# First version of a two-layer graph kernel in raw Bass: 8-head masked attention, residual and layernorm, then a gated GAT/GCN layer, residual and layernorm, with hand-written semaphores

A Trainium2 kernel in raw Bass, reviewed for correctness before it was run.

## The reference

~~~python
import numpy as np
import jax
import jax.numpy as jnp
def _softmax(x, axis=-1):
    return jax.nn.softmax(x, axis=axis)
def _gelu(x):
    return jax.nn.gelu(x, approximate=True)
def _silu(x):
    return jax.nn.silu(x)
def _sigmoid(x):
    return jax.nn.sigmoid(x)
def _layernorm(x, axis=-1, eps=1e-05):
    m = jnp.mean(x, axis=axis, keepdims=True)
    v = jnp.var(x, axis=axis, keepdims=True)
    return (x - m) / jnp.sqrt(v + eps)
def _scatter_add(tgt, idx, src, axis=0):
    return tgt.at[idx].add(src)
def _segment_sum(src, seg, n):
    return jax.ops.segment_sum(src, seg, n)
kernel_name = 'mk_adj_resnorm_d2_adj_r2_4d058d'
def setup_inputs(seed: int=0):
    np.random.seed(seed)
    _w = jnp.asarray
    def _rec_inputs():
        import jax
        import jax.numpy as jnp
        _gk = jax.random.key(seed)
        x = -0.0005207 + 1.001 * jax.random.normal(jax.random.fold_in(_gk, 1), (3327, 256), jnp.float32)
        _a = jax.random.bernoulli(jax.random.fold_in(_gk, 2), 0.00120228, (3327, 3327))
        _af = _a.astype(jnp.float32)
        adj = _af
        return (x, adj)
    x, adj = _rec_inputs()
    def _L0_gnn_setup():
        import jax, jax.numpy as jnp
        import numpy as np
        N = 2048
        INPUT_DIM = 256
        KEY_DIM = 64
        OUT_DIM = 256
        N_HEADS = 8
        IDENTITY_BIAS = 0.01
        MASK_VAL = 1e+16
        def _xavier(key, shape, gain=np.sqrt(2.0)):
            std = gain * np.sqrt(2.0 / (shape[-2] + shape[-1]))
            return jax.random.normal(key, shape, dtype=jnp.float32) * np.float32(std)
        key = jax.random.key(seed)
        kx, ka, kk, kq, kv, ko = jax.random.split(key, 6)
        node_matrix = jax.random.normal(kx, (N, INPUT_DIM), dtype=jnp.float32)
        adjacency_matrix = jax.random.bernoulli(ka, 0.01, (N, N)).astype(jnp.float32)
        Wks = _xavier(kk, (N_HEADS, INPUT_DIM, KEY_DIM))
        Wqs = _xavier(kq, (N_HEADS, INPUT_DIM, KEY_DIM))
        Wvs = _xavier(kv, (N_HEADS, INPUT_DIM, KEY_DIM))
        Wo = _xavier(ko, (N_HEADS, KEY_DIM, OUT_DIM))
        return {'node_matrix': node_matrix, 'adjacency_matrix': adjacency_matrix, 'Wks': Wks, 'Wqs': Wqs, 'Wvs': Wvs, 'Wo': Wo}
    _L0_gnn_all = _L0_gnn_setup()
    _L0_gnn_in = {k: v for k, v in _L0_gnn_all.items() if k in ('Wks', 'Wqs', 'Wvs', 'Wo')}
    del _L0_gnn_all
    def _L1_gnn_setup():
        import jax, jax.numpy as jnp
        import numpy as np
        N = 3072
        D_IN = 256
        D_OUT = 256
        DENSITY = 0.005
        key = jax.random.key(seed)
        ks = jax.random.split(key, 12)
        x = jax.random.normal(ks[0], (N, D_IN), dtype=jnp.float32)
        adj_a = (jax.random.uniform(ks[1], (N, N)) < DENSITY).astype(jnp.float32)
        adj_b = (jax.random.uniform(ks[2], (N, N)) < DENSITY).astype(jnp.float32)
        W_sa = jax.random.normal(ks[3], (D_IN, D_OUT), dtype=jnp.float32) * (1.414 / np.sqrt(D_IN + D_OUT))
        a_sa = jax.random.normal(ks[4], (1, 2 * D_OUT), dtype=jnp.float32) * (1.414 / np.sqrt(1 + 2 * D_OUT))
        stdv = 1.0 / np.sqrt(D_OUT)
        W_gcnb = jax.random.uniform(ks[5], (D_IN, D_OUT), minval=-stdv, maxval=stdv, dtype=jnp.float32)
        b_gcnb = jax.random.uniform(ks[6], (D_OUT,), minval=-stdv, maxval=stdv, dtype=jnp.float32)
        s = 1.0 / np.sqrt(2 * D_IN)
        Wa = jax.random.uniform(ks[7], (1, 2 * D_IN), minval=-s, maxval=s, dtype=jnp.float32)
        ba = jax.random.uniform(ks[8], (1,), minval=-s, maxval=s, dtype=jnp.float32)
        Wb = jax.random.uniform(ks[9], (1, 2 * D_IN), minval=-s, maxval=s, dtype=jnp.float32)
        bb = jax.random.uniform(ks[10], (1,), minval=-s, maxval=s, dtype=jnp.float32)
        return {'x': x, 'adj_a': adj_a, 'adj_b': adj_b, 'W_sa': W_sa, 'a_sa': a_sa, 'W_gcnb': W_gcnb, 'b_gcnb': b_gcnb, 'Wa': Wa, 'ba': ba, 'Wb': Wb, 'bb': bb}
    _L1_gnn_all = _L1_gnn_setup()
    _L1_gnn_in = {k: v for k, v in _L1_gnn_all.items() if k in ('W_sa', 'a_sa', 'W_gcnb', 'b_gcnb', 'Wa', 'ba', 'Wb', 'bb')}
    del _L1_gnn_all
    return {'x': x, 'adj': adj, 'L0_gnn_Wks': _L0_gnn_in['Wks'], 'L0_gnn_Wqs': _L0_gnn_in['Wqs'], 'L0_gnn_Wvs': _L0_gnn_in['Wvs'], 'L0_gnn_Wo': _L0_gnn_in['Wo'], 'L1_gnn_W_sa': _L1_gnn_in['W_sa'], 'L1_gnn_a_sa': _L1_gnn_in['a_sa'], 'L1_gnn_W_gcnb': _L1_gnn_in['W_gcnb'], 'L1_gnn_b_gcnb': _L1_gnn_in['b_gcnb'], 'L1_gnn_Wa': _L1_gnn_in['Wa'], 'L1_gnn_ba': _L1_gnn_in['ba'], 'L1_gnn_Wb': _L1_gnn_in['Wb'], 'L1_gnn_bb': _L1_gnn_in['bb']}
def reference(x, adj, L0_gnn_Wks, L0_gnn_Wqs, L0_gnn_Wvs, L0_gnn_Wo, L1_gnn_W_sa, L1_gnn_a_sa, L1_gnn_W_gcnb, L1_gnn_b_gcnb, L1_gnn_Wa, L1_gnn_ba, L1_gnn_Wb, L1_gnn_bb):
    import jax
    import jax.numpy as jnp
    def _L0_gnn_ref(node_matrix, adjacency_matrix, Wks, Wqs, Wvs, Wo):
        import jax, jax.numpy as jnp
        import numpy as np
        N = 2048
        INPUT_DIM = 256
        KEY_DIM = 64
        OUT_DIM = 256
        N_HEADS = 8
        IDENTITY_BIAS = 0.01
        MASK_VAL = 1e+16
        def _xavier(key, shape, gain=np.sqrt(2.0)):
            std = gain * np.sqrt(2.0 / (shape[-2] + shape[-1]))
            return jax.random.normal(key, shape, dtype=jnp.float32) * np.float32(std)
        n = node_matrix.shape[0]
        kd = Wks.shape[-1]
        eye = jnp.eye(n, dtype=node_matrix.dtype)
        adj = jnp.maximum(adjacency_matrix, eye)
        q = jnp.einsum('nd,hdk->hnk', node_matrix, Wqs)
        k = jnp.einsum('nd,hdk->hnk', node_matrix, Wks)
        v = jnp.einsum('nd,hdk->hnk', node_matrix, Wvs)
        scores = jnp.einsum('hqk,hmk->hqm', q, k) * kd ** (-0.5)
        scores = scores + IDENTITY_BIAS * eye - MASK_VAL * (1.0 - adj)
        att = jax.nn.softmax(scores, axis=-1)
        return jnp.einsum('hqm,hmk,hko->qo', att, v, Wo)
    def _L1_gnn_ref(x, adj_a, adj_b, W_sa, a_sa, W_gcnb, b_gcnb, Wa, ba, Wb, bb):
        import jax, jax.numpy as jnp
        import numpy as np
        N = 3072
        D_IN = 256
        D_OUT = 256
        DENSITY = 0.005
        type_sum_a = adj_a @ x
        type_sum_b = adj_b @ x
        attn_a = jax.nn.sigmoid(jnp.concatenate([type_sum_a, x], axis=1) @ Wa.T + ba)
        attn_b = jax.nn.sigmoid(jnp.concatenate([type_sum_b, x], axis=1) @ Wb.T + bb)
        h = x @ W_sa
        Hd = h.shape[1]
        s_left = h @ a_sa[0, :Hd]
        s_right = h @ a_sa[0, Hd:]
        scores = s_left[:, None] + s_right[None, :]
        e = jnp.where(adj_a != 0, jnp.exp(-jax.nn.leaky_relu(scores, 0.01)), 0.0)
        attn = e / (jnp.sum(e, axis=1, keepdims=True) + 1e-05)
        x_a = attn @ h
        x_b = adj_b @ (x @ W_gcnb) + b_gcnb
        return jax.nn.sigmoid(attn_a * x_a + attn_b * x_b)
    x = _layernorm(x + _L0_gnn_ref(x, adj, L0_gnn_Wks, L0_gnn_Wqs, L0_gnn_Wvs, L0_gnn_Wo), axis=-1)
    x = _layernorm(x + _L1_gnn_ref(x, adj, adj, L1_gnn_W_sa, L1_gnn_a_sa, L1_gnn_W_gcnb, L1_gnn_b_gcnb, L1_gnn_Wa, L1_gnn_ba, L1_gnn_Wb, L1_gnn_bb), axis=-1)
    return x
_drawn_inputs = setup_inputs
def setup_inputs(seed=0):
    import zlib
    import numpy as np
    out = dict(_drawn_inputs(seed))
    spreads = {}
    factors = {'L1_gnn_b_gcnb': 8.0}
    for name, (base, spread) in spreads.items():
        noise = np.random.default_rng([zlib.crc32(name.encode()), seed]).standard_normal(out[name].shape)
        drawn = base * np.exp(spread * noise) if base else spread * noise
        out[name] = jnp.asarray(drawn.astype(out[name].dtype))
    for name, factor in factors.items():
        out[name] = (out[name] * factor).astype(out[name].dtype)
    return out
~~~

## The kernel

A first version; none has passed the check yet.

The kernel pads the 3327 nodes to 26 tiles of 128 rows and keeps the node features, Q/K/V and score rows on chip. The first layer works on head pairs: it projects Q, K and V, adds an adjacency bias prepared on GpSimd, takes the softmax, transposes the probabilities through PSUM and accumulates the output projection into the resident features. The second layer folds the attention vectors into per-node coefficients, aggregates with the adjacency and with the edge weights, and applies the gates and sigmoid. All five engines run their own instruction streams, ordered by counted semaphores, with the eight PSUM banks reused between the phases.

~~~python
from contextlib import ExitStack
import concourse.bass as bass
from concourse import mybir
F32 = mybir.dt.float32
ALU = mybir.AluOpType
ACT = mybir.ActivationFunctionType
AX_X = mybir.AxisListType.X
P = 128
BIG = 1e16
def adj_resnorm(nc, x, xT, adj, Wq, Wk, Wv, Wo, W_sa, W_saT, a_sa, W_gcn, b_gcn, Wab, bab, out):
    NP, D = x.shape
    NT = NP // P
    HK = Wq.shape[1]
    KD = 64
    NHP = HK // P
    DC = D // P
    NCH = 8
    CW = NP // NCH
    GROUPS = [4, 3, 3, 3, 4, 3, 3, 3]
    START = [sum(GROUPS[:g]) for g in range(8)]
    assert sum(GROUPS) == NT and NT % 2 == 0 and CW <= 512
    PROJ = 3 * NCH
    PER_HP = PROJ + NT * 2 * NCH
    EPS = 1e-5
    NORM0 = 3 * NT + 1
    HEAD1 = NORM0 + 5
    STEPS = 12
    LAST = HEAD1 + NT * STEPS + NORM0
    with ExitStack() as ctx:
        def sb(name, shape):
            return ctx.enter_context(nc.sbuf_tensor(name, shape, F32))
        def pb(name, shape):
            return ctx.enter_context(nc.psum_tensor(name, shape, F32))
        def sem(name):
            return ctx.enter_context(nc.semaphore(name))
        ident = sb("ident", [P, P])
        not_eye = sb("not_eye", [P, P])
        eye_bias = sb("eye_bias", [P, P])
        xs = sb("xs", [P, NT, D])
        big = sb("big", [P, 2 * NP])
        xTs = big[:, :].rearrange("p (c n) -> p c n", c=DC)
        wpair = sb("wpair", [P, 3, DC, P])
        wo_s = sb("wo_s", [P, D])
        QK = sb("QK", [P, 2 * NP])
        QT, KT = QK[:, 0:NP], QK[:, NP:2 * NP]
        V = sb("V", [P, NT, P])
        SR = V[:].rearrange("p t m -> p (t m)")
        qtile = sb("qtile", [P, P])
        bias = [sb(f"bias{u}", [P, NP]) for u in range(2)]
        prob = [sb(f"prob{h}", [P, NP]) for h in range(2)]
        PT = [sb(f"PT{h}", [P, NP]) for h in range(2)]
        negmax = sb("negmax", [P, 2])
        rowmax = sb("rowmax", [P, 2])
        rowsum = sb("rowsum", [P, 2])
        rinv = sb("rinv", [P, 2])
        oT = sb("oT", [P, P])
        stats = sb("stats", [P, NT, 6])
        mv = sb("mv", [P, NT, 2])
        std = sb("std", [P, NT])
        rstd = sb("rstd", [P, NT])
        wsa = sb("wsa", [P, DC, D])
        wsaT = sb("wsaT", [P, DC, D])
        asa = sb("asa", [P, DC, 2])
        wgcn = sb("wgcn", [P, DC, D])
        wab = sb("wab", [P, 2 * DC, 2])
        bab_b = sb("bab_b", [P, 2])
        bg_b = sb("bg_b", [P, D])
        coef = sb("coef", [P, DC, 4])
        ones = sb("ones", [P, P])
        wr_b = sb("wr_b", [P, DC, P])
        node = sb("node", [P, NT, 4])
        zs = sb("zs", [P, 2, D])
        zT = sb("zT", [P, 4, P])
        gate = sb("gate", [P, 2])
        esum = sb("esum", [P, 1])
        yt = sb("yt", [P, D])
        ys = QK[:, :].rearrange("p (t d) -> p t d", d=D)
        S = [pb(f"S{b}", [P, 512]) for b in range(4)]
        T = [pb(f"T{b}", [P, 512]) for b in range(2)]
        O = pb("O", [P, 512])
        R = pb("R", [P, 512])
        s_id = sem("s_id")
        s_x = sem("s_x")
        s_w = sem("s_w")
        s_adj = [sem(f"s_adj{u}") for u in range(2)]
        s_bias = [sem(f"s_bias{u}") for u in range(2)]
        s_bias_used = [sem(f"s_bias_used{u}") for u in range(2)]
        s_chunk = sem("s_chunk")
        s_taken = sem("s_taken")
        s_q = sem("s_q")
        s_max = sem("s_max")
        s_dve = sem("s_dve")
        s_exp = sem("s_exp")
        s_tr = [sem(f"s_tr{b}") for b in range(2)]
        s_cp = [sem(f"s_cp{b}") for b in range(2)]
        s_pv = sem("s_pv")
        s_oT = sem("s_oT")
        s_res = sem("s_res")
        s_acc = sem("s_acc")
        s_att = sem("s_att")
        s_v = sem("s_v")
        s_w1 = sem("s_w1")
        s_var = sem("s_var")
        s_std = sem("s_std")
        s_coef = sem("s_coef")
        s_xT = sem("s_xT")
        s_xTc = sem("s_xTc")
        s_sr = sem("s_sr")
        s_node = sem("s_node")
        s_adj1 = [sem(f"s_adj1{u}") for u in range(2)]
        s_leak = sem("s_leak")
        s_ee = sem("s_ee")
        s_z = sem("s_z")
        s_zs = sem("s_zs")
        s_zT = sem("s_zT")
        s_zTc = sem("s_zTc")
        s_f = sem("s_f")
        s_gz = sem("s_gz")
        s_ge = sem("s_ge")
        s_y = sem("s_y")
        s_ye = sem("s_ye")
        s_out = sem("s_out")
        with nc.Block() as block:
            @block.sync
            def _(sp):
                sp.dma_start(xs[:], x.rearrange("(t p) d -> p t d", p=P)).then_inc(s_x, 16)
                sp.dma_start(xTs, xT.rearrange("(c p) n -> p c n", p=P)).then_inc(s_x, 16)
                with sp.Fori(0, NHP) as hp:
                    sp.wait_ge(s_acc, hp * (2 * NT))
                    for w, W in enumerate((Wq, Wk, Wv)):
                        sp.dma_start(wpair[:, w], W.rearrange("(c p) (h m) -> h p c m", p=P, m=P)[bass.ds(hp, 1)].rearrange("h p c m -> (h p) c m")).then_inc(s_w, 16)
                    sp.dma_start(wo_s[:], Wo.rearrange("(h p) d -> h p d", p=P)[bass.ds(hp, 1)].rearrange("h p d -> (h p) d")).then_inc(s_w, 16)
                    with sp.Fori(0, NT // 2) as t2:
                        for u in range(2):
                            sp.wait_ge(s_bias_used[u], hp * (NT // 2) + t2)
                            sp.dma_start(bias[u][:], adj[bass.ds((t2 * 2 + u) * P, P), :]).then_inc(s_adj[u], 16)
                for dst, src in ((wsa[:], W_sa.rearrange("(c p) n -> p c n", p=P)), (wsaT[:], W_saT.rearrange("(c p) n -> p c n", p=P)),
                                 (asa[:], a_sa.rearrange("(c p) n -> p c n", p=P)), (wgcn[:], W_gcn.rearrange("(c p) n -> p c n", p=P)),
                                 (wab[:], Wab.rearrange("(c p) n -> p c n", p=P)), (bab_b[:], bab.partition_broadcast(P)),
                                 (bg_b[:], b_gcn.partition_broadcast(P))):
                    sp.dma_start(dst, src).then_inc(s_w1, 16)
                sp.wait_ge(s_acc, NHP * NT * 2)
                with sp.Fori(0, NT // 2) as t2:
                    for u in range(2):
                        sp.wait_ge(s_z, t2 * 4)
                        sp.dma_start(bias[u][:], adj[bass.ds((t2 * 2 + u) * P, P), :]).then_inc(s_adj1[u], 16)
                sp.wait_ge(s_var, 2)
                sp.wait_ge(s_v, LAST)
                sp.dma_start(out.rearrange("(t p) d -> p t d", p=P), ys[:]).then_inc(s_out, 16)
                sp.wait_ge(s_out, 16)
            @block.gpsimd
            def _(pool):
                pool.memset(ident[:], 0.0).then_inc(s_id, 1)
                pool.memset(eye_bias[:], 0.0).then_inc(s_id, 1)
                pool.memset(not_eye[:], 1.0).then_inc(s_id, 1)
                pool.wait_ge(s_id, 3)
                pool.affine_select(out=ident[:], in_=ident[:], compare_op=ALU.not_equal, fill=1.0, base=0,
                                   pattern=[[-1, P]], channel_multiplier=1).then_inc(s_id, 1)
                pool.affine_select(out=eye_bias[:], in_=eye_bias[:], compare_op=ALU.not_equal, fill=0.01, base=0,
                                   pattern=[[-1, P]], channel_multiplier=1).then_inc(s_id, 1)
                pool.affine_select(out=not_eye[:], in_=not_eye[:], compare_op=ALU.not_equal, fill=0.0, base=0,
                                   pattern=[[-1, P]], channel_multiplier=1).then_inc(s_id, 1)
                pool.wait_ge(s_id, 6)
                with pool.Fori(0, NHP) as hp:
                    with pool.Fori(0, NT // 2) as t2:
                        for u in range(2):
                            it2 = hp * (NT // 2) + t2
                            pool.wait_ge(s_adj[u], it2 * 16 + 16)
                            pool.tensor_scalar(bias[u][:], bias[u][:], BIG, -BIG, ALU.mult, ALU.add).then_inc(s_bias[u], 1)
                            pool.wait_ge(s_bias[u], it2 * 3 + 1)
                            d = bias[u][:, bass.ds((t2 * 2 + u) * P, P)]
                            pool.tensor_tensor(d, d, not_eye[:], ALU.mult).then_inc(s_bias[u], 1)
                            pool.wait_ge(s_bias[u], it2 * 3 + 2)
                            pool.tensor_tensor(d, d, eye_bias[:], ALU.add).then_inc(s_bias[u], 1)
            @block.tensor
            def _(pe):
                pe.wait_ge(s_id, 6)
                pe.wait_ge(s_x, 32)
                with pe.Fori(0, NHP) as hp:
                    pe.wait_ge(s_w, hp * 64 + 64)
                    n = 0
                    for w in range(2):
                        for c in range(NCH):
                            pe.wait_ge(s_taken, hp * PER_HP + n + 1)
                            for dc in range(DC):
                                mm = nc.tensor.matmul(S[n % 4][:, 0:CW], wpair[:, w, dc, :], xTs[:, dc, c * CW:(c + 1) * CW],
                                                      start=dc == 0, stop=dc == DC - 1)
                            mm.then_inc(s_chunk, 1)
                            n += 1
                    for g in range(8):
                        pe.wait_ge(s_taken, hp * PER_HP + n + 1)
                        for b in range(GROUPS[g]):
                            k = START[g] + b
                            for dc in range(DC):
                                mm = nc.tensor.matmul(S[n % 4][:, b * P:(b + 1) * P], xTs[:, dc, k * P:(k + 1) * P],
                                                      wpair[:, 2, dc, :], start=dc == 0, stop=dc == DC - 1)
                        mm.then_inc(s_chunk, 1)
                        n += 1
                    pe.wait_ge(s_taken, hp * PER_HP + n + 4)
                    with pe.Fori(0, NT) as i:
                        it = hp * NT + i
                        pe.wait_ge(s_q, it + 1)
                        for h in range(2):
                            for c in range(NCH):
                                m = h * NCH + c
                                pe.wait_ge(s_taken, hp * PER_HP + i * (2 * NCH) + PROJ + m + 1)
                                nc.tensor.matmul(S[m % 4][:, 0:CW], qtile[h * KD:(h + 1) * KD, :],
                                                 KT[h * KD:(h + 1) * KD, c * CW:(c + 1) * CW],
                                                 start=True, stop=True).then_inc(s_chunk, 1)
                        for h in range(2):
                            pe.wait_ge(s_exp, it * 2 + h + 1)
                            def pv(g):
                                pe.wait_ge(s_cp[g % 2], it * 8 + h * 4 + g // 2 + 1)
                                for b in range(GROUPS[g]):
                                    k = START[g] + b
                                    mm = nc.tensor.matmul(O[h * KD:(h + 1) * KD, 0:P], V[:, k, h * KD:(h + 1) * KD],
                                                          PT[h][:, k * P:(k + 1) * P], start=k == 0, stop=k == NT - 1)
                                return mm
                            for g in range(8):
                                pe.wait_ge(s_cp[g % 2], it * 8 + h * 4 + g // 2)
                                for b in range(GROUPS[g]):
                                    k = START[g] + b
                                    mm = nc.tensor.transpose(T[g % 2][:, b * P:(b + 1) * P], prob[h][:, k * P:(k + 1) * P], ident[:])
                                mm.then_inc(s_tr[g % 2], 1)
                                if g:
                                    pv(g - 1)
                            pv(7).then_inc(s_pv, 1)
                            pe.wait_ge(s_oT, it * 2 + h + 1)
                            pe.wait_ge(s_acc, it * 2 + h)
                            nc.tensor.matmul(R[:, 0:D], oT[h * KD:(h + 1) * KD, :], wo_s[h * KD:(h + 1) * KD, :],
                                             start=True, stop=True).then_inc(s_res, 1)
                pe.wait_ge(s_w1, 16 * 7)
                for dc in range(DC):
                    for oc in range(DC):
                        mm = nc.tensor.matmul(R[:, dc * 2:dc * 2 + 2], wsaT[:, oc, dc * P:(dc + 1) * P], asa[:, oc, :],
                                              start=oc == 0, stop=oc == DC - 1)
                mm.then_inc(s_coef, 1)
                pe.wait_ge(s_v, NORM0)
                for t in range(NT):
                    if t:
                        pe.wait_ge(s_xTc, t)
                    for dc in range(DC):
                        mm = nc.tensor.transpose(S[0][:, dc * P:(dc + 1) * P], xs[:, t, dc * P:(dc + 1) * P], ident[:])
                    mm.then_inc(s_xT, 1)
                pe.wait_ge(s_xTc, NT)
                pe.wait_ge(s_coef, 3)
                for c in range(NCH):
                    if c:
                        pe.wait_ge(s_xTc, NT + c)
                    for dc in range(DC):
                        mm = nc.tensor.matmul(S[1][:, 0:CW], wr_b[:, dc, :], xTs[:, dc, c * CW:(c + 1) * CW],
                                              start=dc == 0, stop=dc == DC - 1)
                    mm.then_inc(s_sr, 1)
                for t in range(NT):
                    for dc in range(DC):
                        mm = nc.tensor.matmul(S[2][:, t * 4:t * 4 + 4], xTs[:, dc, t * P:(t + 1) * P], coef[:, dc, :],
                                              start=dc == 0, stop=dc == DC - 1)
                mm.then_inc(s_node, 1)
                pe.wait_ge(s_node, 2)
                with pe.Fori(0, NT // 2) as t2:
                    for u in range(2):
                        i = t2 * 2 + u
                        it = NHP * NT + t2 * 2 + u
                        for h in range(2):
                            if h == 0:
                                pe.wait_ge(s_adj1[u], t2 * 16 + 16)
                                src = bias[u]
                            else:
                                pe.wait_ge(s_ee, i * 2 + 2)
                                src = prob[0]
                            def agg(g):
                                pe.wait_ge(s_cp[g % 2], it * 8 + h * 4 + g // 2 + 1)
                                for b in range(GROUPS[g]):
                                    k = START[g] + b
                                    mm = nc.tensor.matmul(S[h][:, 0:D], PT[h][:, k * P:(k + 1) * P], xs[:, k, :],
                                                          start=k == 0, stop=k == NT - 1)
                                return mm
                            for g in range(8):
                                pe.wait_ge(s_cp[g % 2], it * 8 + h * 4 + g // 2)
                                for b in range(GROUPS[g]):
                                    k = START[g] + b
                                    mm = nc.tensor.transpose(T[g % 2][:, b * P:(b + 1) * P], src[:, k * P:(k + 1) * P], ident[:])
                                mm.then_inc(s_tr[g % 2], 1)
                                if g:
                                    agg(g - 1)
                            agg(7).then_inc(s_z, 1)
                        pe.wait_ge(s_zs, i + 1)
                        for q in range(4):
                            mm = nc.tensor.transpose(S[2][:, q * P:(q + 1) * P], zs[:, q // 2, (q % 2) * P:(q % 2 + 1) * P], ident[:])
                        mm.then_inc(s_zT, 1)
                        pe.wait_ge(s_zTc, i + 1)
                        pe.wait_ge(s_y, i)
                        for dc in range(DC):
                            nc.tensor.matmul(R[:, 0:D], zT[:, 2 + dc, :], wsa[:, dc, :], start=dc == 0, stop=dc == DC - 1)
                        for dc in range(DC):
                            nc.tensor.matmul(R[:, D:2 * D], zT[:, dc, :], wgcn[:, dc, :], start=dc == 0, stop=dc == DC - 1)
                        for dc in range(DC):
                            mm = nc.tensor.matmul(O[:, 0:2], zT[:, dc, :], wab[:, dc, :], start=dc == 0, stop=dc == DC - 1)
                        mm.then_inc(s_f, 1)
            @block.scalar
            def _(act):
                with act.Fori(0, NHP) as hp:
                    act.wait_ge(s_taken, hp * PER_HP + PROJ + 4)
                    with act.Fori(0, NT) as i:
                        it = hp * NT + i
                        act.wait_ge(s_chunk, hp * PER_HP + i * (2 * NCH) + PROJ)
                        nc.scalar.activation(qtile[:], QT[:, bass.ds(i * P, P)], ACT.Copy, scale=KD ** -0.5).then_inc(s_q, 1)
                        for h in range(2):
                            act.wait_ge(s_max, it * 2 + h + 1)
                            nc.scalar.activation(prob[h][:], prob[h][:], ACT.Exp, bias=negmax[:, h:h + 1],
                                                 accum_out=rowsum[:, h:h + 1]).then_inc(s_exp, 1)
                        for h in range(2):
                            for g in range(0, 8, 2):
                                act.wait_ge(s_tr[0], it * 8 + h * 4 + g // 2 + 1)
                                w = GROUPS[g] * P
                                nc.scalar.activation(PT[h][:, START[g] * P:START[g] * P + w], T[0][:, 0:w], ACT.Copy).then_inc(s_cp[0], 1)
                            act.wait_ge(s_pv, it * 2 + h + 1)
                            nc.scalar.activation(oT[h * KD:(h + 1) * KD, :], O[h * KD:(h + 1) * KD, 0:P], ACT.Copy).then_inc(s_oT, 1)
                act.wait_ge(s_var, 1)
                nc.scalar.activation(std[:], std[:], ACT.Sqrt).then_inc(s_std, 1)
                with act.Fori(0, NT // 2) as t2:
                    for u in range(2):
                        i = t2 * 2 + u
                        it = NHP * NT + t2 * 2 + u
                        for h in range(2):
                            if h == 1:
                                act.wait_ge(s_leak, i + 1)
                                nc.scalar.activation(prob[1][:], prob[1][:], ACT.Exp, scale=-1.0).then_inc(s_ee, 1)
                            for g in range(0, 8, 2):
                                act.wait_ge(s_tr[0], it * 8 + h * 4 + g // 2 + 1)
                                w = GROUPS[g] * P
                                nc.scalar.activation(PT[h][:, START[g] * P:START[g] * P + w], T[0][:, 0:w], ACT.Copy).then_inc(s_cp[0], 1)
                        act.wait_ge(s_zT, i + 1)
                        nc.scalar.activation(zT[:].rearrange("p a b -> p (a b)"), S[2][:], ACT.Copy).then_inc(s_zTc, 1)
                        act.wait_ge(s_gz, i + 1)
                        nc.scalar.activation(gate[:], gate[:], ACT.Exp, scale=-1.0).then_inc(s_ge, 1)
                        act.wait_ge(s_y, i + 1)
                        nc.scalar.activation(yt[:], yt[:], ACT.Exp, scale=-1.0).then_inc(s_ye, 1)
                act.wait_ge(s_var, 2)
                nc.scalar.activation(std[:], std[:], ACT.Sqrt).then_inc(s_std, 1)
            @block.vector
            def _(dve):
                for b in range(4):
                    nc.vector.memset(S[b][:], 0.0).then_inc(s_taken, 1)
                dve.wait_ge(s_x, 32)
                with dve.Fori(0, NHP) as hp:
                    n = 0
                    for buf in (QT, KT):
                        for c in range(NCH):
                            dve.wait_ge(s_chunk, hp * PER_HP + n + 1)
                            nc.vector.tensor_copy(buf[:, c * CW:(c + 1) * CW], S[n % 4][:, 0:CW]).then_inc(s_taken, 1)
                            n += 1
                    for g in range(8):
                        dve.wait_ge(s_chunk, hp * PER_HP + n + 1)
                        w = GROUPS[g] * P
                        nc.vector.tensor_copy(V[:, START[g]:START[g] + GROUPS[g], :].rearrange("p a b -> p (a b)"),
                                              S[n % 4][:, 0:w]).then_inc(s_taken, 1)
                        n += 1
                    with dve.Fori(0, NT // 2) as t2:
                        for u in range(2):
                            it = hp * NT + t2 * 2 + u
                            base = hp * PER_HP + t2 * (4 * NCH) + u * 2 * NCH + PROJ
                            dve.wait_ge(s_bias[u], (hp * (NT // 2) + t2) * 3 + 3)
                            for h in range(2):
                                for c in range(NCH):
                                    m = h * NCH + c
                                    dve.wait_ge(s_chunk, base + m + 1)
                                    nc.vector.tensor_tensor(prob[h][:, c * CW:(c + 1) * CW], S[m % 4][:, 0:CW],
                                                            bias[u][:, c * CW:(c + 1) * CW], ALU.add).then_inc(s_taken, 1)
                                dve.wait_ge(s_taken, base + h * NCH + NCH + 4)
                                top = nc.vector.reduce_max(rowmax[:, h:h + 1], prob[h][:], AX_X)
                                if h == 0:
                                    top.then_inc(s_dve, 1)
                                    dve.wait_ge(s_dve, it + 1)
                                else:
                                    top.then_inc(s_bias_used[u], 1)
                                    dve.wait_ge(s_bias_used[u], hp * (NT // 2) + t2 + 1)
                                nc.vector.tensor_scalar(negmax[:, h:h + 1], rowmax[:, h:h + 1], -1.0, None,
                                                        ALU.mult).then_inc(s_max, 1)
                            for h in range(2):
                                for g in range(1, 8, 2):
                                    dve.wait_ge(s_tr[1], it * 8 + h * 4 + g // 2 + 1)
                                    w = GROUPS[g] * P
                                    nc.vector.tensor_copy(PT[h][:, START[g] * P:START[g] * P + w], T[1][:, 0:w]).then_inc(s_cp[1], 1)
                                dve.wait_ge(s_exp, it * 2 + h + 1)
                                nc.vector.reciprocal(rinv[:, h:h + 1], rowsum[:, h:h + 1]).then_inc(s_att, 1)
                                dve.wait_ge(s_att, it * 2 + h + 1)
                                dve.wait_ge(s_res, it * 2 + h + 1)
                                row = xs[:, bass.ds(t2 * 2 + u, 1), :].rearrange("p a d -> p (a d)")
                                nc.vector.scalar_tensor_tensor(out=row, in0=R[:, 0:D], scalar=rinv[:, h:h + 1], in1=row,
                                                               op0=ALU.mult, op1=ALU.add).then_inc(s_acc, 1)
                                dve.wait_ge(s_acc, it * 2 + h + 1)
                def layernorm(buf, n0, k):
                    with dve.Fori(0, NT) as t:
                        nc.vector.bn_stats(stats[:, bass.ds(t, 1), :].rearrange("p a d -> p (a d)"),
                                           buf[:, bass.ds(t, 1), :].rearrange("p a d -> p (a d)")).then_inc(s_v, 1)
                    dve.wait_ge(s_v, n0 + NT)
                    with dve.Fori(0, NT) as t:
                        nc.vector.bn_aggr(mv[:, bass.ds(t, 1), :].rearrange("p a d -> p (a d)"),
                                          stats[:, bass.ds(t, 1), :].rearrange("p a d -> p (a d)")).then_inc(s_v, 1)
                    dve.wait_ge(s_v, n0 + 2 * NT)
                    nc.vector.tensor_scalar(std[:], mv[:, :, 1], EPS, None, ALU.add).then_inc(s_var, 1)
                    dve.wait_ge(s_std, k + 1)
                    nc.vector.reciprocal(rstd[:], std[:]).then_inc(s_v, 1)
                    dve.wait_ge(s_v, n0 + 2 * NT + 1)
                    with dve.Fori(0, NT) as t:
                        row = buf[:, bass.ds(t, 1), :].rearrange("p a d -> p (a d)")
                        nc.vector.tensor_scalar(row, row, mv[:, bass.ds(t, 1), 0], rstd[:, bass.ds(t, 1)], ALU.subtract,
                                                ALU.mult).then_inc(s_v, 1)
                layernorm(xs, 0, 0)
                dve.wait_ge(s_coef, 1)
                nc.vector.tensor_copy(coef[:, :, 0:2], R[:, 0:2 * DC].rearrange("p (c k) -> p c k", k=2)).then_inc(s_v, 1)
                nc.vector.tensor_copy(coef[:, :, 2:4], wab[:, DC:2 * DC, :]).then_inc(s_v, 1)
                nc.vector.memset(ones[:], 1.0).then_inc(s_v, 1)
                dve.wait_ge(s_v, NORM0 + 3)
                for dc in range(DC):
                    nc.vector.tensor_scalar(wr_b[:, dc, :], ones[:], coef[:, dc, 1:2], None, ALU.mult).then_inc(s_coef, 1)
                for t in range(NT):
                    dve.wait_ge(s_xT, t + 1)
                    nc.vector.tensor_copy(xTs[:, :, t * P:(t + 1) * P],
                                          S[0][:, 0:D].rearrange("p (c n) -> p c n", c=DC)).then_inc(s_xTc, 1)
                for c in range(NCH):
                    dve.wait_ge(s_sr, c + 1)
                    nc.vector.tensor_copy(SR[:, c * CW:(c + 1) * CW], S[1][:, 0:CW]).then_inc(s_xTc, 1)
                dve.wait_ge(s_node, 1)
                nc.vector.tensor_copy(node[:].rearrange("p t k -> p (t k)"), S[2][:, 0:NT * 4]).then_inc(s_node, 1)
                dve.wait_ge(s_node, 2)
                for k in range(2):
                    nc.vector.tensor_scalar(node[:, :, 2 + k], node[:, :, 2 + k], bab_b[:, k:k + 1], None, ALU.add).then_inc(s_v, 1)
                dve.wait_ge(s_v, HEAD1)
                dve.wait_ge(s_xTc, NT + NCH)
                with dve.Fori(0, NT // 2) as t2:
                    for u in range(2):
                        i = t2 * 2 + u
                        it = NHP * NT + t2 * 2 + u
                        n = 0
                        def step(ins):
                            nonlocal n
                            n += 1
                            ins.then_inc(s_v, 1)
                            dve.wait_ge(s_v, i * STEPS + (HEAD1 + n))
                        def copies(h):
                            for g in range(1, 8, 2):
                                dve.wait_ge(s_tr[1], it * 8 + h * 4 + g // 2 + 1)
                                w = GROUPS[g] * P
                                nc.vector.tensor_copy(PT[h][:, START[g] * P:START[g] * P + w], T[1][:, 0:w]).then_inc(s_cp[1], 1)
                        step(nc.vector.tensor_scalar(prob[1][:], SR[:], node[:, bass.ds(i, 1), 0], None, ALU.add))
                        step(nc.vector.scalar_tensor_tensor(out=prob[1][:], in0=prob[1][:], scalar=0.01, in1=prob[1][:],
                                                            op0=ALU.mult, op1=ALU.max))
                        dve.wait_ge(s_adj1[u], t2 * 16 + 16)
                        nc.vector.tensor_tensor(prob[1][:], prob[1][:], bias[u][:], ALU.mult).then_inc(s_leak, 1)
                        copies(0)
                        dve.wait_ge(s_ee, i * 2 + 1)
                        nc.vector.tensor_tensor_reduce(out=prob[0][:], in0=prob[1][:], in1=bias[u][:], scale=1.0, scalar=0.0,
                                                       op0=ALU.mult, op1=ALU.add, accum_out=esum[:]).then_inc(s_ee, 1)
                        copies(1)
                        dve.wait_ge(s_ee, i * 2 + 2)
                        step(nc.vector.tensor_scalar(esum[:], esum[:], 1e-5, None, ALU.add))
                        step(nc.vector.reciprocal(esum[:], esum[:]))
                        dve.wait_ge(s_z, i * 2 + 2)
                        step(nc.vector.tensor_copy(zs[:, 0, :], S[0][:, 0:D]))
                        nc.vector.tensor_scalar(zs[:, 1, :], S[1][:, 0:D], esum[:, 0:1], None, ALU.mult).then_inc(s_zs, 1)
                        dve.wait_ge(s_f, i + 1)
                        nc.vector.tensor_tensor(gate[:], O[:, 0:2], node[:, bass.ds(i, 1), 2:4].rearrange("p a k -> p (a k)"),
                                                ALU.add).then_inc(s_gz, 1)
                        step(nc.vector.tensor_tensor(yt[:], R[:, D:2 * D], bg_b[:], ALU.add))
                        dve.wait_ge(s_ge, i + 1)
                        step(nc.vector.tensor_scalar(gate[:], gate[:], 1.0, None, ALU.add))
                        step(nc.vector.reciprocal(gate[:], gate[:]))
                        step(nc.vector.tensor_scalar(yt[:], yt[:], gate[:, 1:2], None, ALU.mult))
                        nc.vector.scalar_tensor_tensor(out=yt[:], in0=R[:, 0:D], scalar=gate[:, 0:1], in1=yt[:],
                                                       op0=ALU.mult, op1=ALU.add).then_inc(s_y, 1)
                        dve.wait_ge(s_ye, i + 1)
                        step(nc.vector.tensor_scalar(yt[:], yt[:], 1.0, None, ALU.add))
                        step(nc.vector.reciprocal(yt[:], yt[:]))
                        step(nc.vector.tensor_tensor(ys[:, bass.ds(i, 1), :].rearrange("p a d -> p (a d)"), yt[:],
                                                     xs[:, bass.ds(i, 1), :].rearrange("p a d -> p (a d)"), ALU.add))
                        assert n == STEPS
                layernorm(ys, HEAD1 + NT * STEPS, 1)
def kernel(**inputs):
    import numpy as _np
    import concourse.bacc as _bacc
    from concourse import mybir as _mybir
    from concourse.bass_utils import run_bass_kernel_spmd as _run
    a = {k: _np.asarray(v) for k, v in inputs.items()}
    N, D = a["x"].shape
    NP = -(-N // 128) * 128
    x = _np.zeros((NP, D), a["x"].dtype)
    x[:N] = a["x"]
    adj = _np.zeros((NP, NP), a["adj"].dtype)
    adj[:N, :N] = a["adj"]
    def heads_last(w):
        return w.transpose(1, 0, 2).reshape(D, -1)
    laid = {
        "x": x, "xT": x.T, "adj": adj,
        "Wq": heads_last(a["L0_gnn_Wqs"]), "Wk": heads_last(a["L0_gnn_Wks"]), "Wv": heads_last(a["L0_gnn_Wvs"]),
        "Wo": a["L0_gnn_Wo"].reshape(-1, D),
        "W_sa": a["L1_gnn_W_sa"], "W_saT": a["L1_gnn_W_sa"].T, "a_sa": a["L1_gnn_a_sa"].reshape(2, D).T,
        "W_gcn": a["L1_gnn_W_gcnb"], "b_gcn": a["L1_gnn_b_gcnb"],
        "Wab": _np.concatenate([a["L1_gnn_Wa"], a["L1_gnn_Wb"]], 0).T,
        "bab": _np.concatenate([a["L1_gnn_ba"], a["L1_gnn_bb"]]),
    }
    nc = _bacc.Bacc("TRN2", target_bir_lowering=False, num_devices=1)
    arrays, args = {}, []
    for name, v in laid.items():
        v = _np.ascontiguousarray(v)
        arrays[f"in_{name}"] = v
        args.append(nc.dram_tensor(f"in_{name}", v.shape, _mybir.dt.from_np(v.dtype), kind="ExternalInput").ap())
    args.append(nc.dram_tensor("out_0", (NP, D), _mybir.dt.float32, kind="ExternalOutput").ap())
    adj_resnorm(nc, *args)
    r = _run(nc, [arrays], core_ids=[0])
    return r.results[0]["out_0"][:N]
~~~

## The check

The check is the build for the chip, then a run in the instruction-level simulator with its race detector on. The run must end, and the outputs must be finite and agree with the reference within bounds. The ways it can end:

A. it passes
B. a data race: two accesses to the same memory (SBUF, PSUM or DRAM) that nothing orders, a PSUM bank conflict among them
C. a semaphore race: a wait that different increments can meet, or an increment or clear that is not ordered with a wait and can change what the wait sees
D. deadlock or hang: instructions wait on each other for ever, whether the build finds the cycle, the simulator stops, or the run times out
E. NaN or inf turns up in an output or on the way
F. wrong values: finite, but they differ from the reference by more than the check allows
G. a read of memory that was never written or still holds another tile's data, or an access out of bounds
H. the build refuses the kernel: no space, an operand or instruction that the hardware rules do not allow, or a check of the builder such as low-precision accumulation
I. the chip stops the program with an error

## The review, before the run

Sizes: NP = 3328, NT = 26, NHP = 4, CW = 416, PER_HP = 24 + 416 = 440.

**Space.** The SBUF tensors total about 191 KiB per partition, under the roughly 208 KiB usable. PSUM is `S`×4, `T`×2, `O`, `R`: exactly eight banks. There are 47 semaphores.

**S ring.** The memsets bring `s_taken` to 4. Chunk J waits for J+1, which means chunk J−4 was taken. 440, 24 and 16 are all multiples of 4, so `S[m % 4]` stays aligned. DVE waits for `s_chunk` J+1. Safe.

**QT, KT, V, qtile.** PE waits `n + 4` = 28 per pair before scoring. ACT rewrites `qtile` only after `s_chunk` covers the previous tile's 16 chunks. Safe.

**bias (layer 0).** Each refill waits for `s_bias_used[u]`. Pool makes three increments per use, and DVE waits for `*3 + 3`. Safe.

**prob, PT, T.** Each `T` bank gets four copies per head. The waits `it * 8 + h * 4 + g // 2` match, and the numbering continues in layer 1 from `NHP * NT`. PT reuse is covered by `s_pv` (ACT) and `s_res` (DVE). Safe.

**O.** PE waits for `s_oT` before anything later writes the bank. Safe.

**R inside the attention loop.** PE waits `pe.wait_ge(s_acc, it * 2 + h)`, which covers every earlier read by DVE. It does not cover the read of the product about to be written; the next trip's wait does that.

**R after the loop: the doubtful place.** On the last trip it = 103, h = 1. PE waits `s_acc` ≥ 207, writes `R[:, 0:D]` and raises `s_res` to 208. DVE then reads `R[:, 0:D]` in `scalar_tensor_tensor(out=row, in0=R[:, 0:D], ...)` and only then raises `s_acc` to 208.

PE's next instructions are `pe.wait_ge(s_w1, 16 * 7)` and the coefficient matmuls into `R[:, dc * 2:dc * 2 + 2]`. No wait for `s_acc` ≥ 208 stands between them.

`s_w1` does not supply the order. SP issues those seven loads right after its last layer-0 adjacency load, which needs only `s_bias_used[1]` ≥ 51. SP's own `sp.wait_ge(s_acc, NHP * NT * 2)` comes after them. So `s_w1` can reach 112 while row tiles 102 and 103 are still being processed.

PE can therefore issue the coefficient matmuls directly behind the last output projection. They write columns 0–3 of the bank that DVE is about to read or is reading. This is an unordered write against a read on the same bytes and the same bank, which the Trainium skill's PSUM page describes as a collision that hardware does not arbitrate. The later `pe.wait_ge(s_v, NORM0)` comes after these matmuls. Waiting for `s_acc` ≥ `NHP * NT * 2` before them would close it.

**Later uses of R, S and O.** The coefficient read of R is ordered by `s_coef` 3. The layer-1 loop uses `s_y`, `s_zs`, `s_zTc` and `s_node` 2. Safe.

**Mixed-engine semaphores.** `s_coef`, `s_node` and `s_ee` are raised by two engines, but each change from one engine's increments to the other's follows a wait on the previous value. Safe.

**Counts.** Layernorm makes 3·26 + 1 = 79 increments. Five more give HEAD1, and twelve `step` calls per tile match STEPS. LAST = 475 is consistent. No circular wait found: SP, Pool, PE, ACT and DVE visit heads and tiles in the same order.

**Layer-1 adjacency.** The `sp.wait_ge(s_z, t2 * 4)` wait means all readers of the previous pair are done, since the second aggregate follows the masked product that reads `bias[u]`. Safe.

**Numerics.** `adj * BIG - BIG` is 0 or −1e16, and the diagonal is replaced by 0.01. The padded row attends to itself, and its layer-1 denominator is 1e-5, so it stays finite. Folding `W_sa @ a` and moving the aggregate before `W_sa` and `W_gcn` are algebraically right.

**Build.** Row-group slices start at partitions 0 and 64, matmul widths are at most 512, and GpSimd never touches PSUM. Some builder signatures remain a small risk.

Least trust: the handover of `R` from the attention loop to the coefficient matmuls.

A 4%, B 85%, C 2%, D 2%, E 1%, F 2%, G 1%, H 3%, I 0%

Forecast: B

## The result

The version failed with a data race.

~~~text
PsumBankConflict: PSUM bank conflict (core 0): DVE READ(R) and the earlier PE WRITE(R) both use PSUM bank 7, partitions 0-31, and nothing orders them: the earlier instruction is PE instruction #13028 and engine DVE is only synchronized with PE instructions through #13024. Two engines may not access one 2048-byte PSUM bank within the same 32-partition quadrant at the same time, reads included and whether or not their bytes overlap (here partitions 0-127 on PE and 0-127 on DVE): the bank is one single-ported RAM per partition and the hardware does not arbitrate. On trn2 the NEFF runs to completion and NRT reports TRAINIUM_NC_ERROR_TYPE_PSUM_COLLISION (NRT_EXEC_COMPLETED_WITH_ERR, code 1004), a colliding read can return corrupted data and a colliding Activation or DVE write is mostly dropped; measured for every pairing of a PE write, an Activation read or write and a DVE read or write in one block, clean across quadrants and across banks. Order the two with a semaphore wait, or put them on different banks. (neuron-cc's scheduler fences such pairs, in a pass concourse does not run; Tile serializes the accesses to each PSUM bank.)
Prior Instruction I-649 :  PE Matmult out=[dt.float32@R_set+2:[[512, 128], [1, 2]]] in=[dt.float32@asa_set+2:[[4, 128], [1, 2]], dt.float32@wsaT_set+384:[[512, 128], [1, 128]]] start_tensor_calc=False stop_tensor_calc=True tile_size=(128, 128) tile_position=(0, 0)  update:S[s_coef]++1
Current Instruction I-1768 : DVE TensorScalarPtr wait:S[s_res]>=R[DVE_tmp_1762] out=[dt.float32@xs_set:R[DVE_tmp_1742][[6656, 128], [1, 256]]] in=[dt.float32@R_set:[[512, 128], [1, 256]], dt.float32@rinv_set+1:[[2, 128], [1, 1]], dt.float32@xs_set:R[DVE_tmp_1742][[6656, 128], [1, 256]]] op0=AluOpType.mult reverse0=False op1=AluOpType.add reverse1=False apply_transpose=False is_tensor_scalar_addr=False is_scalar_tensor_tensor=True is_tensor_tensor_scan=False negate_second_output=False  update:S[s_acc]++1
~~~

## The repair

A later version passed the same check. Against the failing version:

~~~diff
--- before.py
+++ after.py
@@ -34,7 +34,6 @@
         def sem(name):
             return ctx.enter_context(nc.semaphore(name))
         ident = sb("ident", [P, P])
-        not_eye = sb("not_eye", [P, P])
         eye_bias = sb("eye_bias", [P, P])
         xs = sb("xs", [P, NT, D])
         big = sb("big", [P, 2 * NP])
@@ -151,30 +150,14 @@
             @block.gpsimd
             def _(pool):
                 pool.memset(ident[:], 0.0).then_inc(s_id, 1)
-                pool.memset(eye_bias[:], 0.0).then_inc(s_id, 1)
-                pool.memset(not_eye[:], 1.0).then_inc(s_id, 1)
-                pool.wait_ge(s_id, 3)
-                pool.affine_select(out=ident[:], in_=ident[:], compare_op=ALU.not_equal, fill=1.0, base=0,
-                                   pattern=[[-1, P]], channel_multiplier=1).then_inc(s_id, 1)
-                pool.affine_select(out=eye_bias[:], in_=eye_bias[:], compare_op=ALU.not_equal, fill=0.01, base=0,
-                                   pattern=[[-1, P]], channel_multiplier=1).then_inc(s_id, 1)
-                pool.affine_select(out=not_eye[:], in_=not_eye[:], compare_op=ALU.not_equal, fill=0.0, base=0,
-                                   pattern=[[-1, P]], channel_multiplier=1).then_inc(s_id, 1)
-                pool.wait_ge(s_id, 6)
-                with pool.Fori(0, NHP) as hp:
-                    with pool.Fori(0, NT // 2) as t2:
-                        for u in range(2):
-                            it2 = hp * (NT // 2) + t2
-                            pool.wait_ge(s_adj[u], it2 * 16 + 16)
-                            pool.tensor_scalar(bias[u][:], bias[u][:], BIG, -BIG, ALU.mult, ALU.add).then_inc(s_bias[u], 1)
-                            pool.wait_ge(s_bias[u], it2 * 3 + 1)
-                            d = bias[u][:, bass.ds((t2 * 2 + u) * P, P)]
-                            pool.tensor_tensor(d, d, not_eye[:], ALU.mult).then_inc(s_bias[u], 1)
-                            pool.wait_ge(s_bias[u], it2 * 3 + 2)
-                            pool.tensor_tensor(d, d, eye_bias[:], ALU.add).then_inc(s_bias[u], 1)
+                pool.memset(eye_bias[:], -BIG).then_inc(s_id, 1)
+                pool.wait_ge(s_id, 2)
+                for m, one in ((ident, 1.0), (eye_bias, 0.01)):
+                    pool.affine_select(out=m[:], in_=m[:], compare_op=ALU.not_equal, fill=one, base=0,
+                                       pattern=[[-1, P]], channel_multiplier=1).then_inc(s_id, 1)
             @block.tensor
             def _(pe):
-                pe.wait_ge(s_id, 6)
+                pe.wait_ge(s_id, 4)
                 pe.wait_ge(s_x, 32)
                 with pe.Fori(0, NHP) as hp:
                     pe.wait_ge(s_w, hp * 64 + 64)
@@ -196,7 +179,6 @@
                                                       wpair[:, 2, dc, :], start=dc == 0, stop=dc == DC - 1)
                         mm.then_inc(s_chunk, 1)
                         n += 1
-                    pe.wait_ge(s_taken, hp * PER_HP + n + 4)
                     with pe.Fori(0, NT) as i:
                         it = hp * NT + i
                         pe.wait_ge(s_q, it + 1)
@@ -230,6 +212,7 @@
                             nc.tensor.matmul(R[:, 0:D], oT[h * KD:(h + 1) * KD, :], wo_s[h * KD:(h + 1) * KD, :],
                                              start=True, stop=True).then_inc(s_res, 1)
                 pe.wait_ge(s_w1, 16 * 7)
+                pe.wait_ge(s_acc, NHP * NT * 2)
                 for dc in range(DC):
                     for oc in range(DC):
                         mm = nc.tensor.matmul(R[:, dc * 2:dc * 2 + 2], wsaT[:, oc, dc * P:(dc + 1) * P], asa[:, oc, :],
@@ -343,6 +326,7 @@
                 for b in range(4):
                     nc.vector.memset(S[b][:], 0.0).then_inc(s_taken, 1)
                 dve.wait_ge(s_x, 32)
+                dve.wait_ge(s_id, 4)
                 with dve.Fori(0, NHP) as hp:
                     n = 0
                     for buf in (QT, KT):
@@ -360,7 +344,13 @@
                         for u in range(2):
                             it = hp * NT + t2 * 2 + u
                             base = hp * PER_HP + t2 * (4 * NCH) + u * 2 * NCH + PROJ
-                            dve.wait_ge(s_bias[u], (hp * (NT // 2) + t2) * 3 + 3)
+                            it2 = hp * (NT // 2) + t2
+                            dve.wait_ge(s_adj[u], it2 * 16 + 16)
+                            nc.vector.tensor_scalar(bias[u][:], bias[u][:], BIG, -BIG, ALU.mult, ALU.add).then_inc(s_bias[u], 1)
+                            dve.wait_ge(s_bias[u], it2 * 2 + 1)
+                            diag = bias[u][:, bass.ds((t2 * 2 + u) * P, P)]
+                            nc.vector.tensor_tensor(diag, diag, eye_bias[:], ALU.max).then_inc(s_bias[u], 1)
+                            dve.wait_ge(s_bias[u], it2 * 2 + 2)
                             for h in range(2):
                                 for c in range(NCH):
                                     m = h * NCH + c
@@ -395,9 +385,8 @@
                         nc.vector.bn_stats(stats[:, bass.ds(t, 1), :].rearrange("p a d -> p (a d)"),
                                            buf[:, bass.ds(t, 1), :].rearrange("p a d -> p (a d)")).then_inc(s_v, 1)
                     dve.wait_ge(s_v, n0 + NT)
-                    with dve.Fori(0, NT) as t:
-                        nc.vector.bn_aggr(mv[:, bass.ds(t, 1), :].rearrange("p a d -> p (a d)"),
-                                          stats[:, bass.ds(t, 1), :].rearrange("p a d -> p (a d)")).then_inc(s_v, 1)
+                    for t in range(NT):
+                        nc.vector.bn_aggr(mv[:, t, :], stats[:, t, :]).then_inc(s_v, 1)
                     dve.wait_ge(s_v, n0 + 2 * NT)
                     nc.vector.tensor_scalar(std[:], mv[:, :, 1], EPS, None, ALU.add).then_inc(s_var, 1)
                     dve.wait_ge(s_std, k + 1)
~~~

## Which parts matter

Each of these was run through the same check:

- only the part of the repair at lines 154 to 177 (from `pool.memset(eye_bias[:], 0.0).then_inc(s_id, 1)`) of the failing version: deadlocked ("DeadlockException: Deadlock detected! / simulate(): machine quiescent with 11 timeline(s) still parked — deadlock: /   core 0 I-1154: parked on DeviceAcquire { device: Engine { engine: Activation, component: WAIT_STAGE }, role: OTHER, parts: DeviceParts { mask: 65535, mode: 0 } }")
- only the part of the repair at lines 199 to 199 (from `pe.wait_ge(s_taken, hp * PER_HP + n + 4)`) of the failing version: failed with a data race, as before
- only the part of the repair at lines 233 to 233 (from `for dc in range(DC):`) of the failing version: passed the check
- only the part of the repair at lines 346 to 346 (from `with dve.Fori(0, NHP) as hp:`) of the failing version: failed with a data race, as before
- only the part of the repair at lines 363 to 400 (from `dve.wait_ge(s_bias[u], (hp * (NT // 2) + t2) * 3 + 3)`) of the failing version: failed with a data race ("RaceCondition: Single-core race (core 0) / READ(bias0) without proper synchronization with prior op WRITE(bias0) which is Pool instruction #13, but this READ is only synchronized with Pool instructions through #11. / Prior Instruction I-181 :  PL TensorScalarPtr wait:S[s_adj0]>=R[Pool_tmp_178] out=[dt.float32@bias0_set:[[3328, 128], [1, 3328]]] in=[dt.float32@bias0_set:[[3328, 128], [1, 3328]], 10000000000000000, -10000000000000000] op0=AluOpType.mult reverse0=False op1=AluOpType.add reverse1=False apply_transpose=False is_tensor_scalar_addr=False is_sca")

## Why

**The fault.** Bank `R` passes from the attention loop to the coefficient matmuls with nothing ordering DVE's last read in that loop against them. In the loop, each output projection waits `pe.wait_ge(s_acc, it * 2 + h)`, so it starts only after DVE has finished reading the product before it. The read of the product being written is covered by the wait of the next trip. The last trip has no next trip.

With NHP = 4 and NT = 26 the last tile is it = 103. For h = 1, PE waits for `s_acc` ≥ 207, writes `R[:, 0:D]` and raises `s_res` to 208. DVE then reads `in0=R[:, 0:D]` and raises `s_acc` to 208 when it is done. PE's next lines are `pe.wait_ge(s_w1, 16 * 7)` and the four matmuls into `R[:, dc * 2:dc * 2 + 2]`.

`s_w1` orders nothing here. SP issues those seven loads after its last layer-0 adjacency load, which needs only `s_bias_used[1]` ≥ 51. That value is reached at the row maximum of tile 101. SP's own `sp.wait_ge(s_acc, NHP * NT * 2)` comes after the loads.

**The message.** Per head pair PE issues 32 matmuls for Q and K and 52 for V. For each tile it issues 16 score matmuls plus 2 × (26 transposes + 26 value matmuls + 1 projection) = 122. That gives 84 + 26 × 122 = 3256 per pair and 13024 for four pairs.

So #13024 is the last output projection, and #13028 is the fourth coefficient matmul. Its operands agree: `R_set+2`, `wsaT_set+384` and `asa_set+2` are dc = 1, oc = 1, with the `s_coef` update. The DVE instruction reads `rinv_set+1`, which is h = 1, and waits on `s_res`. It is the last residual update, ordered after the projection and unordered against the four matmuls behind it.

**The repair.** The line that cures it is `pe.wait_ge(s_acc, NHP * NT * 2)` before the coefficient matmuls. `s_acc` is raised by the DVE instruction that reads `R`, so 208 means that this read is complete. The wait adds no cycle, because that DVE instruction needs nothing from PE beyond `s_res` 208, which the projection issued ahead of the wait raises. This line alone passed the check, so it is a real ordering and it is sufficient.

**The rest has nothing to do with this fault.**
- Removing `pe.wait_ge(s_taken, hp * PER_HP + n + 4)` left the race as before. That wait repeats what `s_q` already carries, since ACT waits for `s_taken` ≥ `hp * PER_HP + PROJ + 4` first.
- Adding `dve.wait_ge(s_id, 4)` alone also left it as before.
- Moving the bias preparation from GpSimd to DVE is one change in two parts. The GpSimd part alone, which also lowers PE's first wait from 6 to 4, deadlocked: DVE still waits for `s_bias[u]`, and nothing raises it any more. The DVE part alone raced with Pool on `bias0`, since both engines then rewrite the tile. Both are results of half an edit.
- Unrolling the `bn_aggr` loop was run only together with the DVE part. The pass without it shows that it is not needed.

**Not settled.** The runs do not show why the bias work was moved, or how the failing version's numbers would have come out.

## On a chip

Yes, by the Trainium skill's PSUM page: a TensorE write and a VectorE read of one bank and quadrant at the same time raise a collision error (status 1004) and mostly give the reader wrong data. By the code, even without overlap in time, matmuls landing before the read would replace columns 0–3 of the last tile's projection, which are added into `xs`. Whether a given run on a chip meets this timing is not shown.

## The review in hindsight

The forecast was right in letter, place and cause. The step that decided it was following `R` past the end of the loop and asking which wait covers the read of the last product: the in-loop wait "covers every earlier read by DVE. It does not cover the read of the product about to be written", with 207 against 208 worked out.

The second deciding step was not accepting `s_w1` as an ordering. The review traced SP's program, found that the loads need only `s_bias_used[1]` ≥ 51, and noted that SP's wait on `s_acc` stands after them. It also named the wait that later passed by itself.

It found the remaining `R`, `S` and `O` handovers and the `bias` and semaphore counts safe. The run with only the one added wait passed, which agrees with that.

## What to carry to other kernels

Where a loop protects a buffer by waiting at the top of a trip for the previous trip's reader, that wait does not cover the last trip's reader. Check that the first code after the loop that writes the same buffer or PSUM bank is ordered after that read, for example by a wait for the full count.

A wait on a load's semaphore orders the write against a compute engine's read only if the load was itself issued after that read was known to be complete, so trace the issuing engine's program. Check PSUM by bank and quadrant: four columns written for a new purpose conflict with an unordered read by another engine of any columns in the same bank and quadrant.
